# A change to a kernel

A Trainium2 kernel in Tile. Each change is traced through the code before it is run; then its result is given, and at the end why.

## The reference

~~~python
import numpy as np
import jax
import jax.numpy as jnp
def _softmax(x, axis=-1):
    return jax.nn.softmax(x, axis=axis)
def _gelu(x):
    return jax.nn.gelu(x, approximate=True)
def _silu(x):
    return jax.nn.silu(x)
def _sigmoid(x):
    return jax.nn.sigmoid(x)
def _layernorm(x, axis=-1, eps=1e-05):
    m = jnp.mean(x, axis=axis, keepdims=True)
    v = jnp.var(x, axis=axis, keepdims=True)
    return (x - m) / jnp.sqrt(v + eps)
def _scatter_add(tgt, idx, src, axis=0):
    return tgt.at[idx].add(src)
def _segment_sum(src, seg, n):
    return jax.ops.segment_sum(src, seg, n)
kernel_name = 'mk_gnn_ffn_d1_gnn_r8_190ec1'
def setup_inputs(seed: int=0):
    np.random.seed(seed)
    _w = jnp.asarray
    def _rec_inputs():
        import jax
        import jax.numpy as jnp
        _gk = jax.random.key(seed)
        x = -0.0002117 + 1 * jax.random.normal(jax.random.fold_in(_gk, 1), (12500, 256), jnp.float32)
        _s = jax.random.randint(jax.random.fold_in(_gk, 2), (100000,), 0, 12500, jnp.int32)
        _d = jax.random.randint(jax.random.fold_in(_gk, 3), (100000,), 0, 12500, jnp.int32)
        _loop = jnp.arange(12500, dtype=jnp.int32)
        src = jnp.concatenate([_s, _d, _loop])
        dst = jnp.concatenate([_d, _s, _loop])
        _o = jnp.argsort(dst, stable=True)
        src = src[_o]
        dst = dst[_o]
        edge_weight = jax.random.uniform(jax.random.fold_in(_gk, 12), (212500,), jnp.float32, 0.0, 1)
        return (x, src, dst, edge_weight)
    x, src, dst, edge_weight = _rec_inputs()
    def _L0_gnn_setup():
        import jax, jax.numpy as jnp
        import numpy as np
        N = 12500
        E = 400000
        F = 256
        EPS = 1e-05
        def _spmm_plus_eye(rows, cols, vals, X):
            msgs = vals[:, None] * X[cols]
            agg = jax.ops.segment_sum(msgs, rows, num_segments=N)
            return agg + X
        def _batchnorm_relu(x, gamma, beta):
            mean = jnp.mean(x, axis=0)
            var = jnp.mean(jnp.square(x - mean), axis=0)
            xn = (x - mean) * jax.lax.rsqrt(var + EPS)
            return jax.nn.relu(xn * gamma + beta)
        key = jax.random.key(seed)
        k1, k2, k3, k4, k5, k6 = jax.random.split(key, 6)
        stdv = 1.0 / np.sqrt(F)
        return {'feature': jax.random.normal(k1, (N, F), dtype=jnp.float32), 'rows': jax.random.randint(k2, (E,), 0, N, dtype=jnp.int32), 'cols': jax.random.randint(k3, (E,), 0, N, dtype=jnp.int32), 'vals': jax.random.uniform(k4, (E,), dtype=jnp.float32), 'W1': jax.random.uniform(k5, (F, F), jnp.float32, -stdv, stdv), 'W2': jax.random.uniform(k6, (F, F), jnp.float32, -stdv, stdv), 'gamma': jnp.ones((F,), jnp.float32), 'beta': jnp.zeros((F,), jnp.float32)}
    _L0_gnn_all = _L0_gnn_setup()
    _L0_gnn_in = {k: v for k, v in _L0_gnn_all.items() if k in ('W1', 'W2', 'gamma', 'beta')}
    del _L0_gnn_all
    def _L0_ffn_setup():
        import jax, jax.numpy as jnp
        import numpy as np
        NUM_EXPERTS = 8
        TOP_K = 2
        B, S, D = (8, 1024, 256)
        def _moe(tokens, router_w, w1, b1, w2, b2):
            N = tokens.shape[0]
            E = router_w.shape[0]
            logits = tokens.astype(jnp.float32) @ router_w.astype(jnp.float32).T
            probs = jax.nn.softmax(logits, axis=-1)
            rw, re = jax.lax.top_k(probs, TOP_K)
            if TOP_K > 1:
                rw = rw / jnp.maximum(rw.sum(-1, keepdims=True), 1e-12)
            rw = rw.astype(tokens.dtype)
            combine = jnp.zeros((N, E), tokens.dtype).at[jnp.arange(N)[:, None], re].set(rw)
            out = tokens
            for e in range(E):
                h = jax.nn.gelu(tokens @ w1[e] + b1[e], approximate=False)
                y = h @ w2[e] + b2[e]
                out = out + combine[:, e:e + 1] * y
            return out
        key = jax.random.key(seed)
        ks = jax.random.split(key, 4)
        scale = 1.0 / np.sqrt(D).astype(np.float32)
        return {'input_embeddings': jax.random.normal(ks[0], (B, S, D), jnp.float32), 'router_w': jax.random.normal(ks[1], (NUM_EXPERTS, D), jnp.float32) * scale, 'w1': jax.random.normal(ks[2], (NUM_EXPERTS, D, D), jnp.float32) * scale, 'b1': jnp.zeros((NUM_EXPERTS, D), jnp.float32), 'w2': jax.random.normal(ks[3], (NUM_EXPERTS, D, D), jnp.float32) * scale, 'b2': jnp.zeros((NUM_EXPERTS, D), jnp.float32)}
    _L0_ffn_all = _L0_ffn_setup()
    _L0_ffn_in = {k: v for k, v in _L0_ffn_all.items() if k in ('router_w', 'w1', 'b1', 'w2', 'b2')}
    del _L0_ffn_all
    return {'x': x, 'src': src, 'dst': dst, 'edge_weight': edge_weight, 'L0_gnn_W1': _L0_gnn_in['W1'], 'L0_gnn_W2': _L0_gnn_in['W2'], 'L0_gnn_gamma': _L0_gnn_in['gamma'], 'L0_gnn_beta': _L0_gnn_in['beta'], 'L0_ffn_router_w': _L0_ffn_in['router_w'], 'L0_ffn_w1': _L0_ffn_in['w1'], 'L0_ffn_b1': _L0_ffn_in['b1'], 'L0_ffn_w2': _L0_ffn_in['w2'], 'L0_ffn_b2': _L0_ffn_in['b2']}
def reference(x, src, dst, edge_weight, L0_gnn_W1, L0_gnn_W2, L0_gnn_gamma, L0_gnn_beta, L0_ffn_router_w, L0_ffn_w1, L0_ffn_b1, L0_ffn_w2, L0_ffn_b2):
    import jax
    import jax.numpy as jnp
    def _L0_gnn_ref(feature, rows, cols, vals, W1, W2, gamma, beta):
        import jax, jax.numpy as jnp
        import numpy as np
        N = 12500
        E = 400000
        F = 256
        EPS = 1e-05
        def _spmm_plus_eye(rows, cols, vals, X):
            msgs = vals[:, None] * X[cols]
            agg = jax.ops.segment_sum(msgs, rows, num_segments=N)
            return agg + X
        def _batchnorm_relu(x, gamma, beta):
            mean = jnp.mean(x, axis=0)
            var = jnp.mean(jnp.square(x - mean), axis=0)
            xn = (x - mean) * jax.lax.rsqrt(var + EPS)
            return jax.nn.relu(xn * gamma + beta)
        support = feature @ W1
        out = _spmm_plus_eye(rows, cols, vals, support)
        out = _batchnorm_relu(out, gamma, beta)
        out = _spmm_plus_eye(rows, cols, vals, out @ W2)
        return out
    def _L0_ffn_ref(input_embeddings, router_w, w1, b1, w2, b2):
        import jax, jax.numpy as jnp
        import numpy as np
        NUM_EXPERTS = 8
        TOP_K = 2
        B, S, D = (8, 1024, 256)
        def _moe(tokens, router_w, w1, b1, w2, b2):
            N = tokens.shape[0]
            E = router_w.shape[0]
            logits = tokens.astype(jnp.float32) @ router_w.astype(jnp.float32).T
            probs = jax.nn.softmax(logits, axis=-1)
            rw, re = jax.lax.top_k(probs, TOP_K)
            if TOP_K > 1:
                rw = rw / jnp.maximum(rw.sum(-1, keepdims=True), 1e-12)
            rw = rw.astype(tokens.dtype)
            combine = jnp.zeros((N, E), tokens.dtype).at[jnp.arange(N)[:, None], re].set(rw)
            out = tokens
            for e in range(E):
                h = jax.nn.gelu(tokens @ w1[e] + b1[e], approximate=False)
                y = h @ w2[e] + b2[e]
                out = out + combine[:, e:e + 1] * y
            return out
        b, s, d = input_embeddings.shape
        tokens = input_embeddings.reshape(b * s, d)
        return _moe(tokens, router_w, w1, b1, w2, b2).reshape(b, s, d)
    x = x + _L0_gnn_ref(_layernorm(x, axis=-1), src, dst, edge_weight, L0_gnn_W1, L0_gnn_W2, L0_gnn_gamma, L0_gnn_beta)
    x = x + _L0_ffn_ref(_layernorm(x, axis=-1)[None], L0_ffn_router_w, L0_ffn_w1, L0_ffn_b1, L0_ffn_w2, L0_ffn_b2)[0]
    return x
_drawn_inputs = setup_inputs
def setup_inputs(seed=0):
    import zlib
    import numpy as np
    out = dict(_drawn_inputs(seed))
    spreads = {'L0_gnn_gamma': (1.0, 0.2),
     'L0_gnn_beta': (0.0, 0.1),
     'L0_ffn_b1': (0.0, 0.675),
     'L0_ffn_b2': (0.0, 0.457)}
    factors = {}
    for name, (base, spread) in spreads.items():
        noise = np.random.default_rng([zlib.crc32(name.encode()), seed]).standard_normal(out[name].shape)
        drawn = base * np.exp(spread * noise) if base else spread * noise
        out[name] = jnp.asarray(drawn.astype(out[name].dtype))
    for name, factor in factors.items():
        out[name] = (out[name] * factor).astype(out[name].dtype)
    return out
~~~

## The kernel

This version passes the check below. Parts that the changes do not touch are left out, as marked.

~~~python
from contextlib import ExitStack
import concourse.bass as bass
import concourse.tile as tile
from concourse import mybir
from concourse.bass import ds
from concourse.masks import make_identity
from concourse._compat import with_exitstack
F32 = mybir.dt.float32
BF16 = mybir.dt.bfloat16
I32 = mybir.dt.int32
U16 = mybir.dt.uint16
AF = mybir.ActivationFunctionType
ALU = mybir.AluOpType
AX = mybir.AxisListType
PSUM = bass.MemoryType.PSUM
DRAM = bass.MemoryType.DRAM
P = 128
# ... lines 18 to 36 left out
):
    nc = tc.nc
    N, F = x.shape
    E = src.shape[0]
    NX = router_w.shape[0]
    KF = F // P
    NT = (N + P - 1) // P
    LAST = N - (NT - 1) * P
    G = 4
    groups = [(g, min(G, NT - g)) for g in range(0, NT, G)]
    EC = E // P
# ... lines 48 to 56 stand in the diff
    def rows(t):
        return LAST if t == NT - 1 else P
    cpool = ctx.enter_context(tc.tile_pool(name="const", bufs=1))
    accp = ctx.enter_context(tc.tile_pool(name="accp", bufs=1))
    dpool = ctx.enter_context(tc.tile_pool(name="dram", bufs=1, space=DRAM))
    class List:
        def __init__(self, name, slots, edges, down=False, joint=False):
            self.name, self.size, self.down, self.joint = name, slots * P * P, down, joint
            share = edges / E
            self.mean = (E - N) * share / N
            if joint:
                self.quads = [self.quad(g0, n) for g0, n in groups]
                self.WB = max(q[3] for q in self.quads)
            else:
                self.WB = self.blocks(0)
            self.NSB = int(N * share + 3 * (N * share) ** 0.5) // P + 2
            self.NEXT = NT * (1 + joint)
            self.NOV = self.size // P + self.NEXT
            self.OC = (self.NOV + P - 1) // P
            self.FRONT = P * joint
            self.PAD = (max(self.WB, self.NSB) + 1) * P
            self.edges = dpool.tile([self.FRONT + self.size + self.PAD, 3], I32, name=f"list{name}")
            self.ovrow = dpool.tile([P * self.OC, 2], I32, name=f"ovrow{name}")
            self.ovrel = dpool.tile([P * self.OC, 1], F32, name=f"ovrel{name}")
            self.NS = len(groups) if joint else NT
            self.starts = cpool.tile([1, self.NS + 1], I32, name=f"starts{name}")
            self.selfs = cpool.tile([1, 2], I32, name=f"selfs{name}")
            self.nover = cpool.tile([1, 1], I32, name=f"nover{name}")
        def blocks(self, t):
            mean = self.mean * rows(t)
            return int((mean + 2.5 * mean ** 0.5 + P - 1) // P)
        def quad(self, g0, n):
            tiles = list(range(g0, g0 + n))
            if self.down:
                tiles.reverse()
            lo, hi, a = [], [], 0.0
            for t in tiles:
                b = a + self.mean * rows(t)
                lo.append(max(0, int((a - 3.2 * a ** 0.5) // P)))
                hi.append(int((b + 3.2 * b ** 0.5 + P - 1) // P))
# ... lines 97 to 104 stand in the diff
    iota_all = cpool.tile([P, G * P], F32, name="iota_all")
    nc.gpsimd.iota(iota_all, pattern=[[1, G * P]], base=0, channel_multiplier=0,
                   allow_small_or_imprecise_dtypes=True)
    iota_row = iota_all[:, :P]
# ... lines 109 to 119 left out
    wg2 = cpool.tile([P, KF, F], F32, name="wg2")
    gam = cpool.tile([P, KF], F32, name="gam")
    bet = cpool.tile([P, KF], F32, name="bet")
    acc = accp.tile([P, NT, F], F32, name="acc")
    acc_flat = acc.rearrange("p t f -> p (t f)")
    accT = acc.rearrange("p t (k c) -> p k t c", k=KF)
    tab1 = dpool.tile([N, F], F32, name="tab1")
# ... lines 127 to 141 left out
    def layernorm(pool, z, y, n):
        mv = pool.tile([P, G, 2], F32, name="mv")
        for c in range(n):
            st = pool.tile([P, nc.vector.BN_STATS_DIM], F32, name="bnst")
            nc.vector.bn_stats(st, y[:, c, :])
            nc.vector.bn_aggr(mv[:, c, :], st)
        rstd = pool.tile([P, G], F32, name="rstd")
# ... lines 149 to 162 left out
    def beyond(lst, table):
        with tc.tile_pool(name="ovp", bufs=1) as op, \
                tc.tile_pool(name="ps_v", bufs=1, space=PSUM) as pso:
# ... lines 166 to 194 left out
        at = pool.tile([P, 2, n], I32, name=f"sat{n}")
# ... lines 196 to 201 left out
    def self_beyond(lst):
        with tc.tile_pool(name="slp", bufs=1) as op, \
                tc.tile_pool(name="ps_v", bufs=1, space=PSUM) as pso:
            n = nc.values_load(lst.selfs[0:1, 0:1], min_val=0, max_val=E // P + 1)
            with tc.For_i(0, n, 1):
                at = nc.values_load(lst.selfs[0:1, 1:2], engines=(mybir.EngineType.SP,), min_val=0,
                                    max_val=lst.FRONT + lst.size)
                win = op.tile([P, 1, 3], I32, name="win")
                nc.sync.dma_start(win[:, 0, :], lst.edges[ds(at, P), :])
                rt = self_rows(op, win, 1)
                ps = pso.tile([P, NT], F32, name="ps")
                self_block(op, rt[:, 0, :], rt[:, 1, :], win[:, 0, 2:3].bitcast(F32), ps, True, True)
                nc.vector.tensor_tensor(selfw, selfw, ps, op=ALU.add)
                nc.vector.tensor_single_scalar(lst.selfs[:, 1:2], lst.selfs[:, 1:2], P, op=ALU.add)
    def window(pool, lst, t):
        nb = lst.blocks(t)
        if t % 14 == 0:
            m = min(14, NT - t)
            _, at = nc.values_load_multi_w_load_instructions(
# ... lines 221 to 227 left out
    WB = LM.WB
    def spmm(pools, lst, table, turn, beside=None):
        wp, gp, slp, psg = pools
# ... lines 231 to 237 left out
        def prepare(k):
# ... lines 239 to 241 left out
            if j == 0:
                ready(t)
                rel = wp.tile([P, WB], F32, name="rel")
                nb = lst.blocks(t)
# ... lines 246 to 265 left out
        at = 0
# ... lines 267 to 280 left out
    def spmm4(pools, lst, table, turn, beside=None):
        rp, wp, gp, slp, psg, ring = pools
# ... lines 283 to 285 left out
        def load(q):
            if q >= len(groups) or q in raws:
                return
            nb = lst.quads[q][3]
            if q % 14 == 0:
                m = min(14, len(groups) - q)
                _, lst.at = nc.values_load_multi_w_load_instructions(
                    lst.starts[0:1, q:q + m], engines=(mybir.EngineType.SP,), min_val=0,
                    max_val=lst.FRONT + lst.size)
            raw = rp.tile([WQ, P, 3], I32, name="raw")
            nc.sync.dma_start(raw[:nb], lst.edges[ds(lst.at[q % 14], nb * P), :]
                              .rearrange("(b p) r -> b p r", p=P))
            raws[q] = raw
        def turned(q):
            if q >= len(groups) or q in wins:
                return
            nb = lst.quads[q][3]
# ... lines 303 to 313 left out
        def prepare(k):
# ... lines 315 to 317 left out
            tiles, lo, hi, nb = lst.quads[q]
# ... lines 319 to 327 left out
        def step(k):
            q, b = todo[k]
            tiles, lo, hi, nb = lst.quads[q]
# ... lines 331 to 344 left out
            for t, l, h in zip(tiles, lo, hi):
# ... lines 346 to 360 left out
                if b == h - 1:
                    if not left:
                        m = min(2, g0 + len(tiles) - pair)
                        pend.append((k + LAG, lambda v=(pair, ps, m): turn.done(*v)))
        at = 0
        for q, (g0, n) in enumerate(groups):
            between = turn(g0)
            m = lst.quads[q][3]
            done = 0
            for i in range(m):
                while pend and pend[0][0] <= at:
                    pend.pop(0)[1]()
                step(at)
                at += 1
                while done * m < len(between) * (i + 1):
                    between[done]()
                    done += 1
                if beside:
# ... lines 379 to 387 stand in the diff
                stack.enter_context(tc.tile_pool(name="gat", bufs=12)),
                stack.enter_context(tc.tile_pool(name="sel", bufs=11)),
                stack.enter_context(tc.tile_pool(name="ps_g", bufs=2, space=PSUM)), ring)
    def pools_of(stack):
        return (stack.enter_context(tc.tile_pool(name="win", bufs=6)),
                stack.enter_context(tc.tile_pool(name="gat", bufs=12)),
                stack.enter_context(tc.tile_pool(name="sel", bufs=12)),
                stack.enter_context(tc.tile_pool(name="ps_g", bufs=2, space=PSUM)))
    first_product = ctx.enter_context(ExitStack())
    ep = first_product.enter_context(tc.tile_pool(name="edges", bufs=1))
    wg1 = ep.tile([P, KF, F], F32, name="wg1")
    recp = first_product.enter_context(tc.tile_pool(name="rec", bufs=2))
    SMAX = 4 * P
    smask = ep.tile([P, SMAX], U16, name="smask")
    sheld = ep.tile([P, SMAX], F32, name="sheld")
# ... lines 403 to 409 stand in the diff
        return 0.1 + 0.00104 * n
    def size(ap):
        n = 1
        for d in ap.shape[1:]:
            n *= d
        return n
    def shaped(t, at, ap):
# ... lines 417 to 420 left out
        return t.rearrange(f"p ({' '.join(names)}) -> p {' '.join(names)}",
                           **dict(zip(names, ap.shape[1:])))
    class Part:
        def __init__(self, name, slots, c0, sign):
            self.name, self.n, self.c0, self.sign = name, slots, c0, sign
            self.keys = [ep.tile([P, P, slots], F32, name=f"key{name}{i}") for i in range(2)]
            self.wts = ep.tile([P, P, slots], F32, name=f"wts{name}")
            self.row = ep.tile([P, slots * P], I32, name=f"row{name}")
            self.mask = ep.tile([P, slots * P // 2], U16, name=f"mask{name}")
            self.held = ep.tile([P, slots * P // 2], F32, name=f"held{name}")
            self.lt = ep.tile([P, NT + 2], F32, name=f"lt{name}")
            self.cur = 0
            self.beside = None
            top = (slots - 1).bit_length()
            self.where = list(range(slots)) + [None] * ((1 << top) - slots)
        def load(self, queues):
            flat = "p c s -> p (c s)"
            to_w = self.wts.rearrange(flat)
            to_d = self.keys[1].rearrange(flat).bitcast(I32)
            n = min(EC - self.c0, self.n * P)
            if n < self.n * P:
                nc.vector.memset(self.row[:, n:], NT * P)
                nc.vector.memset(to_d[:, n:], 0)
                nc.vector.memset(to_w[:, n:], 0.0)
            for q, to, of in zip(queues, (self.row, to_d, to_w), (src, dst, edge_weight)):
                q.dma_start(to[:, :n],
                            of[:EC * P].rearrange("(p c) -> p c", p=P)[:, self.c0:self.c0 + n])
                if n < self.n * P and REST:
                    q.dma_start(to[:REST, n:n + 1], of[EC * P:E].rearrange("(p c) -> p c", c=1))
        def make_keys(self):
            flat = "p c s -> p (c s)"
            n = self.n * P
            k0, k1 = (k.rearrange(flat) for k in self.keys)
            t, d = k0.bitcast(I32), k1.bitcast(I32)
            nc.vector.tensor_tensor(t, self.row, d, op=ALU.is_equal)
            yield cost(n)
            nc.vector.tensor_single_scalar(t, t, 14, op=ALU.logical_shift_left)
            yield cost(n)
            nc.vector.tensor_tensor(self.row, self.row, t, op=ALU.bitwise_or)
            yield cost(n)
            nc.vector.tensor_scalar(t, self.row, 14, KEY, op0=ALU.logical_shift_left,
                                    op1=ALU.bitwise_or)
            yield cost(n)
            nc.vector.tensor_tensor(d, d, t, op=ALU.bitwise_or)
            yield cost(n)
            nc.vector.tensor_scalar(k0, k1, sgn, self.sign, op0=ALU.mult, op1=ALU.mult)
            yield cost(n)
            nc.vector.tensor_copy(self.row.bitcast(F32), self.row)
            yield cost(n)
        def count(self, t):
            nc.scalar.activation(junk[:, :self.n * P], self.row.bitcast(F32), AF.Sign,
                                 bias=thr[:, t:t + 1], accum_out=less[:, t:t + 1])
        def counted(self, ring):
            nc.vector.memset(less[:, 0:1], float(self.n * P))
            pc = ring.tile([P, 4, P], F32, name="pt")[:, 0, :NT + 2]
            nc.tensor.matmul(pc, ones, less, start=True, stop=True)
            yield 1.0
            nc.vector.tensor_scalar(self.lt, pc, -0.5, 0.5 * self.n * P * P, op0=ALU.mult,
                                    op1=ALU.add)
            yield 0.3
    def exchange(p, views):
        at, todo = 0, []
        for (ka, kb), (oa, ob), (wa, wb) in zip(views(p.keys[p.cur]), views(p.keys[1 - p.cur]),
                                                views(p.wts)):
            todo.append((ka, kb, oa, ob, wa, wb, shaped(p.mask, at, ka), shaped(p.held, at, ka)))
            at += size(ka)
# ... lines 487 to 493 stand in the diff
                nc.scalar.copy(k2, kb)
                moved.append((ka, k2, oa, ob, wa, wb, m, h, w2))
                at += size(ka)
# ... lines 497 to 502 left out
        for ka, kb, oa, ob, wa, wb, m, h, w2 in todo:
            c = cost(size(ka))
            if not p.beside:
# ... lines 506 to 528 left out
    def runs(items, most=4):
        out = []
        for it in items:
            if out and out[-1][2] < most:
                first, step, m = out[-1]
# ... lines 534 to 543 left out
    def exchange_slots(prs):
        for pa, pb in sorted({(a[0].name, b[0].name) for a, b in prs}):
            mine = [(a, b) for a, b in prs if (a[0].name, b[0].name) == (pa, pb)]
            qa, qb = mine[0][0][0], mine[0][1][0]
            for f, d, m in runs([(a[1], b[1]) for a, b in mine]):
                ka, kb = every(qa.keys[qa.cur], f[0], d[0], m), every(qb.keys[qb.cur], f[1], d[1], m)
                wa, wb = every(qa.wts, f[0], d[0], m), every(qb.wts, f[1], d[1], m)
                mk, h, kh = shaped(smask, 0, ka), shaped(sheld, 0, ka), shaped(skhel, 0, ka)
                c = cost(size(ka))
                nc.scalar.copy(h, wa)
                nc.vector.tensor_copy(kh, ka)
                yield c
                nc.vector.tensor_tensor(mk, ka, kb, op=ALU.is_gt)
                yield c
                nc.vector.tensor_tensor(ka, ka, kb, op=ALU.min)
                yield c
                nc.vector.tensor_tensor(kb, kh, kb, op=ALU.max)
                yield c
                nc.vector.copy_predicated(wa, mk, wb)
                yield 2 * c
                nc.vector.copy_predicated(wb, mk, h)
                yield 2 * c
    def slot_step(where, j, low):
        prs = []
        for i in range(len(where)):
            if i >> j & 1:
                continue
            a, b = where[i], where[i + (1 << j)]
            if a is not None and b is not None:
                prs.append((a, b))
            elif (a is None) != (b is None):
                one = a if b is None else b
                where[i], where[i + (1 << j)] = (None, one) if low(i) else (one, None)
        return prs
    def swap(p, ring, negate=None):
        for word, t in ((0, p.keys[p.cur]), (1, p.wts)):
            for b in range(0, p.n, 4):
                n = min(4, p.n - b)
                pt = ring.tile([P, 4, P], F32, name="pt")
                for s in range(n):
                    nc.tensor.transpose(pt[:, s, :], t[:, :, b + s], ident)
                pt, to = pt[:, :n, :].rearrange("p s c -> p c s"), t[:, :, b:b + n]
                if negate is None or word:
                    nc.scalar.copy(to, pt)
                else:
                    for view, scale in negate(b, n):
                        nc.scalar.activation(view(to), view(pt), AF.Copy, scale=scale)
# ... lines 591 to 607 left out
    def row_to_slot(b, n):
        parts = []
# ... lines 610 to 614 left out
    def slot_signs(flip):
        def parts(b, n):
# ... lines 617 to 623 left out
    SWAP = 5.0
    def network(p, ring):
# ... lines 626 to 632 left out
        where, top = p.where, (p.n - 1).bit_length()
        for k in range(LG + 1, 2 * LG + top + 1):
            r = k - 2 * LG
            if r < 0:
                swap(p, ring, row_bits(k - LG - 1))
            elif r == 0:
                swap(p, ring, row_to_slot)
            else:
                swap(p, ring, slot_signs({where[i] for i in range(1 << top) if where[i] is not None
                                          and ((i >> (r - 1)) ^ (i >> r if r < top else 0)) & 1}))
            yield SWAP
            for j in reversed(range(r)):
                prs = slot_step(where, j, lambda i: r < top and i >> r & 1)
                yield from exchange_slots([((p, a), (p, b)) for a, b in prs])
                yield "step"
            for j in reversed(range(min(LG, k - LG))):
                yield from exchange(p, bit(j))
                yield "step"
            swap(p, ring)
            yield SWAP
# ... lines 653 to 677 stand in the diff
            t = p.keys[1 - p.cur].bitcast(I32)[:, :, s]
            rec = recp.tile([P, P, 3], I32, name="rec")
            nc.scalar.copy(rec[:, :, 2].bitcast(F32), p.wts[:, :, s])
            nc.vector.tensor_scalar(t, k, 14, 2 * SELF - 1, op0=ALU.logical_shift_right,
                                    op1=ALU.bitwise_and)
            yield cost(P)
            if lst.joint:
                nc.vector.tensor_scalar(rec[:, :, 0], k, SELF - 1, KEY, op0=ALU.bitwise_and,
                                        op1=ALU.bitwise_or)
            else:
                nc.vector.tensor_single_scalar(rec[:, :, 0], k, SELF - 1, op=ALU.bitwise_and)
            yield cost(P)
            nc.vector.tensor_copy(rec[:, :, 1].bitcast(F32), t)
            a = lst.FRONT + i * P * P
            nc.scalar.dma_start(lst.edges[a:a + P * P, :]
                                .rearrange("(p c) r -> p c r", p=P), rec)
            yield cost(P)
    begin = ep.tile([P, NT], F32, name="begin")
    total = ep.tile([P, NT], F32, name="total")
    sb = ep.tile([1, 2], F32, name="sb")
    exi = ep.tile([P, 2 * NT], I32, name="exi")
# ... lines 699 to 705 stand in the diff
    def begins(lst, lt):
        if lst.down:
            nc.vector.tensor_scalar(begin, lt[:, 1:NT + 1], -1.0, float(lst.FRONT + lst.size),
                                    op0=ALU.mult, op1=ALU.add)
            nc.vector.memset(sb[:, 1:2], float(lst.FRONT))
        else:
            nc.vector.tensor_single_scalar(begin, lt[:, :NT], float(lst.FRONT), op=ALU.add)
            nc.vector.tensor_single_scalar(sb[:, 1:2], lt[0:1, NT + 1:], float(lst.FRONT),
                                           op=ALU.add)
        yield 0.4
        if lst.joint:
            first = [q[0][0] for q in lst.quads]
            nc.vector.tensor_copy(lst.starts[:, :WHOLE], begin[0:1, first[0]:WHOLE * G:G])
            if WHOLE < len(groups):
                nc.vector.tensor_copy(lst.starts[:, WHOLE:WHOLE + 1], begin[0:1, first[-1]:first[-1] + 1])
# ... lines 721 to 724 left out
        nc.vector.tensor_scalar(sb[:, 0:1], lt[0:1, NT + 1:], -1.0,
# ... lines 726 to 746 left out
    def beyond_quads(lst):
        lo, hi = cap[:, :NT], cap[:, NT:]
        ends = ojunk[:, :NT]
        yield 0.1
        for t0, t1, step, q in [(c, WHOLE * G, G, 0) for c in range(G)] + \
                [(t, t + 1, 1, len(groups) - 1) for t in range(WHOLE * G, NT)]:
            tiles, l, h, _ = lst.quads[q]
# ... lines 754 to 762 left out
        nc.vector.tensor_tensor(lo, lo, ends, op=ALU.min)
        nc.vector.tensor_tensor(hi, hi, begin, op=ALU.max)
# ... lines 765 to 773 left out
    def offsets(lst):
# ... lines 775 to 789 left out
        OC = lst.OC
# ... lines 791 to 814 left out
    def self_weights(lst, pool, pairs, psl):
        at = nc.values_load(lst.starts[0:1, lst.NS:], engines=(mybir.EngineType.SP,), min_val=0,
                            max_val=lst.FRONT + lst.size)
        win = pool.tile([P, lst.NSB, 3], I32, name=f"swin{lst.name}")
        nc.sync.dma_start(win, lst.edges[ds(at, lst.NSB * P), :].rearrange("(p b) r -> p b r", p=P))
        yield SWAP
        ps = psl.tile([P, NT], F32, name="psl")
        rt = self_rows(pool, win, lst.NSB)
        yield 0.8
        for b in range(lst.NSB):
            self_block(pairs, rt[:, 0, b:b + 1], rt[:, 1, b:b + 1], win[:, b, 2:3].bitcast(F32), ps,
                       b == 0, b == lst.NSB - 1)
            yield 0.7
        nc.vector.tensor_tensor(selfw, selfw, ps, op=ALU.add)
        yield 0.3
    class Beside:
        def __init__(self, *gens):
            self.gens, self.spent, self.allowed = list(gens), 0.0, 0.0
        def give(self, us):
            self.allowed += us
            while self.gens and self.spent < self.allowed:
                for c in self.gens[0]:
                    if c != "step":
                        self.spent += c
                        if self.spent >= self.allowed:
                            break
                else:
                    self.gens.pop(0)
        def rest(self):
            for g in self.gens:
# ... lines 845 to 852 stand in the diff
    ringb = first_product.enter_context(tc.tile_pool(name="ps_b", bufs=2, space=PSUM))
# ... lines 854 to 872 stand in the diff
                nc.scalar.dma_start(l.edges[:l.FRONT, :], zero[:, :3])
        nc.gpsimd.iota(par, pattern=[[0, 2]], base=0, channel_multiplier=1)
        nc.vector.tensor_single_scalar(par[:, 1:2], par[:, 0:1], 1, op=ALU.bitwise_and)
        nc.vector.tensor_copy(sgn, par[:, 1:2])
        nc.vector.tensor_scalar(sgn, sgn, -2.0, 1.0, op0=ALU.mult, op1=ALU.add)
        nc.gpsimd.iota(thr, pattern=[[-P, NT + 2]], base=0, channel_multiplier=0,
                       allow_small_or_imprecise_dtypes=True)
        nc.vector.tensor_single_scalar(thr, thr, 0.5, op=ALU.add)
# ... lines 881 to 886 stand in the diff
            nc.vector.tensor_single_scalar(mean[:, a:b], mean[:, a:b], -1.0 / F, op=ALU.mult)
# ... lines 888 to 894 stand in the diff
        def ln_scale(t):
            nc.scalar.activation(acc[:, t, :], acc[:, t, :], AF.Identity, bias=shift[:, t:t + 1],
# ... lines 897 to 962 stand in the diff
        tp = stack.enter_context(tc.tile_pool(name="aggT", bufs=2))
        pst = stack.enter_context(tc.tile_pool(name="ps_t", bufs=1, space=PSUM))
        pso = stack.enter_context(tc.tile_pool(name="ps_o", bufs=1, space=PSUM))
        aggs, owns = {}, {}
        def own_rows(g0):
            n = min(G, NT - g0)
            own = tp.tile([P, G, F], F32, name="own")
            if g0 + n == NT and LAST < P:
                nc.vector.memset(own[:, n - 1, :], 0.0)
            load_rows(nc.sync, own, tab1, g0, n)
            owns[g0] = own
        def added(t, ps, m):
            agg = ap_.tile([P, 2, F], F32, name="agg")
            nc.vector.tensor_tensor(agg[:, :m, :], ps[:, :m, :], acc[:, t:t + m, :], op=ALU.add)
            for i in range(m):
                aggs[t + i] = agg[:, i, :]
        def project1(g0):
# ... lines 980 to 983 left out
            def begin():
                for k in range(KF):
                    pts.append(pst.tile([P, G * P], F32, name=f"pt{k}"))
                aT.append(tp.tile([P, KF, G * P], F32, name="aT", bufs=1))
            def tr(c):
                agg = aggs[g0 + c]
                nc.vector.scalar_tensor_tensor(agg, owns[g0][:, c, :], selfw[:, g0 + c:g0 + c + 1],
                                               agg, op0=ALU.mult, op1=ALU.add)
# ... lines 992 to 996 left out
            def mm(j):
# ... lines 998 to 1004 left out
                nc.vector.bn_stats(stats[:, j, g0 // G, :], po[:, :V])
            steps.append(begin)
            for c in range(n):
                steps.append(lambda c=c: tr(c))
            for k in range(KF):
                steps.append(lambda k=k: ev(k))
# ... lines 1011 to 1029 stand in the diff
                return []
            if g0 == G:
# ... lines 1032 to 1038 stand in the diff
    first_product.close()
    mp = ctx.enter_context(tc.tile_pool(name="moe_w", bufs=1))
    w1s = mp.tile([P, NX, KF, F], F32, name="w1s")
    nc.scalar.dma_start(w1s, w1.rearrange("e (k p) n -> p e k n", p=P))
    w2s = mp.tile([P, NX, KF, F], F32, name="w2s")
# ... lines 1044 to 1046 left out
    b2s = mp.tile([P, NX, F], F32, name="b2s")
    nc.scalar.dma_start(b2s, b2.rearrange("(o e) f -> o e f", o=1).to_broadcast([P, NX, F]))
    rws = mp.tile([NX, F], F32, name="rws")
# ... lines 1050 to 1053 left out
    with tc.tile_pool(name="bn1", bufs=1) as b1p, \
            tc.tile_pool(name="ps_b", bufs=4, space=PSUM) as psb, tc.manual_schedule():
# ... lines 1056 to 1079 left out
    with ExitStack() as stack, tc.manual_schedule():
        pools = pools_of(stack)
# ... lines 1082 to 1084 left out
        pst = stack.enter_context(tc.tile_pool(name="ps_t", bufs=1, space=PSUM))
# ... lines 1086 to 1113 left out
        def experts(g0):
# ... lines 1115 to 1135 left out
            def route():
# ... lines 1137 to 1146 left out
                pb = small("pb", NX)
# ... lines 1148 to 1157 left out
                for i in range(2):
                    top = tot if i == 0 else small("top")
# ... lines 1160 to 1163 left out
                    first = small("first")
# ... lines 1165 to 1190 left out
            def down(e, c0):
                m = min(2, n - c0)
                py = psy.tile([P, 2, F], F32, name="py")
# ... lines 1194 to 1236 left out
def kernel(**inputs):
# ... lines 1238 to 1244 left out
    for name in _INS:
        a = _np.ascontiguousarray(inputs[name])
        arrays[f"in_{name}_dram"] = a
        args.append(nc.dram_tensor(f"in_{name}_dram", a.shape, _mybir.dt.from_np(a.dtype), kind="ExternalInput").ap())
    for i, (shape, dtype) in enumerate(_OUTS):
        dt = _mybir.dt.from_np(_np.dtype(dtype))
        args.append(nc.dram_tensor(f"out_{i}_dram", shape, dt, kind="ExternalOutput").ap())
# ... lines 1252 to 1256 left out
~~~

## The check

Each version is built for the chip and then run in the instruction-level simulator with its race detector on. The run must end, and the outputs must be finite and agree with the reference within bounds. A version can fail by a data race, a semaphore race, a deadlock, NaN or inf, wrong values, a read of memory that it has not written, or a refusal by the build. The simulator fills memory that was never written with NaN and refuses most reads of bytes that still belong to an earlier tile. Tile gives a tile its slot at its first write; tiles of one tag take their slots in the order in which the code first writes them, while other ready work may be reordered; a deadlock over slots is found when the kernel is built.

## Change 1, to the kernel above

~~~diff
--- before.py
+++ after.py
@@ -48,9 +48,9 @@
     REST = E - EC * P
     LG = P.bit_length() - 1
     NB = (EC + (REST > 0) + P - 1) // P
-    NBB = 1 << (NB.bit_length() - 1)
-    NBA = NB - NBB
-    assert 0 < NBA and NBA * P <= EC
+    LAST_TWO = NB // 3
+    SLOTS = [(NB - 2 * LAST_TWO) // 2, (NB - 2 * LAST_TWO + 1) // 2, LAST_TWO, LAST_TWO]
+    assert SLOTS[0] > 1 and (NB - 1) * P <= EC
     KEY = 0x20000000
     SELF = 1 << 14
     assert NT * P < SELF
@@ -97,8 +97,8 @@
                 a = b
             nb = int((a + 3.0 * a ** 0.5 + P - 1) // P)
             return tiles, lo, [min(h, nb) for h in hi], nb
-    LA = List("a", NBA, NBA * P * P, down=True, joint=True)
-    LB = List("b", NBB, E - NBA * P * P, joint=True)
+    lists = [List(name, n, min(n * P * P, E - sum(SLOTS[:i]) * P * P), down=i in (1, 2), joint=True)
+             for i, (name, n) in enumerate(zip("abcd", SLOTS))]
     LM = List("m", NB, E)
     ident = cpool.tile([P, P], F32, name="ident")
     make_identity(nc, ident)
@@ -379,9 +379,9 @@
                     beside()
         for _, f in pend:
             f()
-    WQ = max(LA.WB, LB.WB)
+    WQ = max(lst.WB for lst in lists)
     SELW = max(sum(l <= b < h for l, h in zip(lo, hi))
-               for lst in (LA, LB) for _, lo, hi, nb in lst.quads for b in range(nb))
+               for lst in lists for _, lo, hi, nb in lst.quads for b in range(nb))
     def pools4_of(stack, ring):
         return (stack.enter_context(tc.tile_pool(name="raw", bufs=2)),
                 stack.enter_context(tc.tile_pool(name="win", bufs=2)),
@@ -403,7 +403,7 @@
     skhel = ep.tile([P, SMAX], F32, name="skhel")
     thr = ep.tile([P, NT + 2], F32, name="thr")
     less = ep.tile([P, NT + 2], F32, name="less")
-    junk = ep.tile([P, NBB * P], BF16, name="junk")
+    junk = ep.tile([P, max(SLOTS) * P], BF16, name="junk")
     sgn = ep.tile([P, 1], F32, name="sgn")
     par = ep.tile([P, 2], I32, name="par")
     def cost(n):
@@ -487,7 +487,7 @@
         p.cur = 1 - p.cur
         if p.beside:
             names = ("opk", "opw", "oph")
-            ops = [p.beside.tile([P, p.n * P // 2], F32, name=n) for n in names]
+            ops = [p.beside.tile([P, max(SLOTS) * P // 2], F32, name=n) for n in names]
             at, moved = 0, []
             for ka, kb, oa, ob, wa, wb, m, h in todo:
                 k2, w2, h = (shaped(t, at, ka) for t in ops)
@@ -653,25 +653,29 @@
             for j in reversed(range(LG)):
                 yield from exchange(p, bit(j))
                 yield "step"
-    def merge(pb, pa, ring, where):
-        n = len(pb.where)
-        where += [(pb, s) for s in pb.where] + [None if s is None else (pa, s) for s in pa.where]
-        where += [None] * (2 * n - len(where))
-        swap(pa, ring, lambda b, n: [(lambda t: t, -1.0)])
-        yield SWAP
-        swap(pb, ring)
-        yield SWAP
+    def merge(first, second, turned, ring, where):
+        half = 1 << (max(len(first), len(second)) - 1).bit_length()
+        where += [None] * (half - len(first)) + first + second + [None] * (half - len(second))
+        parts = []
+        for p, _ in first + second:
+            if p not in parts:
+                parts.append(p)
+        for p in parts:
+            swap(p, ring, (lambda b, n: [(lambda t: t, -1.0)]) if p in turned else None)
+            yield SWAP
         for j in reversed(range(len(where).bit_length() - 1)):
-            yield from exchange_slots(slot_step(where, j, lambda i: True))
+            yield from exchange_slots(slot_step(where, j, lambda i: False))
         for j in reversed(range(LG)):
-            for p in (pa, pb):
+            for p in parts:
                 yield from exchange(p, bit(j))
-        for p in (pa, pb):
+        for p in parts:
             swap(p, ring)
             yield SWAP
         for j in reversed(range(LG)):
-            for p in (pa, pb):
+            for p in parts:
                 yield from exchange(p, bit(j))
+    def in_order(where):
+        return [w for w in where if w is not None]
     def decode(lst, order):
         for i, (p, s) in enumerate(order):
             k = p.keys[p.cur].bitcast(I32)[:, :, s]
@@ -699,7 +703,7 @@
     cap, ext, oend, off, step_, ones_t, ojunk = (
         ep.tile([P, 2 * NT], F32, name=n)
         for n in ("cap", "ext", "oend", "off", "step_", "ones_t", "ojunk"))
-    OCX = max(lst.OC for lst in (LA, LB, LM))
+    OCX = max(lst.OC for lst in (*lists, LM))
     WHOLE = NT // G
     oix, ot, oo = (ep.tile([P, OCX], F32, name=n) for n in ("oix", "ot", "oo"))
     ovi = ep.tile([P, OCX, 2], I32, name="ovi")
@@ -845,8 +849,13 @@
                 for _ in g:
                     pass
             self.gens = []
-    pa = Part("a", NBA, 0, -1.0)
-    pb = Part("b", NBB, NBA * P, 1.0)
+    parts = [Part(lst.name, n, sum(SLOTS[:i]) * P, -1.0 if lst.down else 1.0)
+             for i, (lst, n) in enumerate(zip(lists, SLOTS))]
+    def listed(i):
+        p, lst = parts[i], lists[i]
+        yield from p.counted(ringb)
+        yield from begins(lst, p.lt)
+        yield from decode(lst, [(p, s) for s in in_order(p.where)])
     slp = first_product.enter_context(tc.tile_pool(name="selfp", bufs=1))
     sap = first_product.enter_context(tc.tile_pool(name="selfs", bufs=2))
     psl = first_product.enter_context(tc.tile_pool(name="ps_l", bufs=1, space=PSUM))
@@ -854,19 +863,20 @@
     pools = pools4_of(first_product, ringb)
     with ExitStack() as stack, tc.tile_pool(name="ln", bufs=1) as lp, tc.manual_schedule():
         ringa = stack.enter_context(tc.tile_pool(name="ps_a", bufs=3, space=PSUM))
-        pa.load((nc.sync, nc.scalar, nc.sync))
+        parts[0].load((nc.sync, nc.scalar, nc.sync))
         if LAST < P:
             nc.vector.memset(acc[:, NT - 1, :], 0.0)
-        pb.load((nc.scalar, nc.scalar, nc.scalar))
+        for p in parts[1:]:
+            p.load((nc.scalar, nc.scalar, nc.scalar))
         for g0, n in groups:
             load_rows(nc.sync, acc[:, g0:g0 + n, :], x, g0, n)
         nc.sync.dma_start(wg1, gnn_w1.rearrange("(k p) n -> p k n", p=P))
         nc.sync.dma_start(wg2, gnn_w2.rearrange("(k p) n -> p k n", p=P))
         nc.sync.dma_start(gam, gamma.rearrange("(k p) -> p k", p=P))
         nc.sync.dma_start(bet, beta.rearrange("(k p) -> p k", p=P))
-        zero = lp.tile([P, max(l.PAD for l in (LA, LB, LM)) * 3 // P], I32, name="zero")
+        zero = lp.tile([P, max(l.PAD for l in (*lists, LM)) * 3 // P], I32, name="zero")
         nc.gpsimd.memset(zero, 0)
-        for l in (LA, LB, LM):
+        for l in (*lists, LM):
             nc.scalar.dma_start(l.edges[l.FRONT + l.size:, :].rearrange("(p b) r -> p (b r)", p=P),
                                 zero[:, :l.PAD * 3 // P])
             if l.FRONT:
@@ -881,6 +891,8 @@
         nc.vector.memset(thr[:, NT + 1:], 0.5 - SELF)
         lnj = lp.tile([P, F], F32, name="lnj")
         mean, rstd, shift = (lp.tile([P, NT], F32, name=n) for n in ("mean", "rstd", "shift"))
+        TA = NT * 3 // 8
+        lnv = lp.tile([P, NT - TA, 2], F32, name="lnv")
         def ln_sum(t):
             nc.scalar.activation(lnj, acc[:, t, :], AF.Identity, accum_out=mean[:, t:t + 1])
         def ln_mean(a, b):
@@ -888,7 +900,13 @@
         def ln_square(t):
             nc.scalar.activation(lnj, acc[:, t, :], AF.Square, bias=mean[:, t:t + 1],
                                  accum_out=rstd[:, t:t + 1])
+        def ln_stats(t):
+            st = lp.tile([P, nc.vector.BN_STATS_DIM], F32, name="lnst")
+            nc.vector.bn_stats(st, acc[:, t, :])
+            nc.vector.bn_aggr(lnv[:, t - TA, :], st)
         def ln_rstd():
+            nc.vector.tensor_single_scalar(mean[:, TA:], lnv[:, :, 0], -1.0, op=ALU.mult)
+            nc.vector.tensor_single_scalar(rstd[:, TA:], lnv[:, :, 1], float(F), op=ALU.mult)
             nc.scalar.activation(rstd, rstd, AF.Sqrt, bias=eps, scale=1.0 / F)
             nc.vector.reciprocal(rstd, rstd)
             nc.vector.tensor_tensor(shift, mean, rstd, op=ALU.mult)
@@ -897,66 +915,69 @@
                                  scale=rstd[:, t:t + 1])
         def ln_store(g0, n):
             store_rows(nc.sync, tab1, acc[:, g0:g0 + n, :], g0, n)
-        side = []
-        half = NT // 2
-        for a, b in ((0, half), (half, NT)):
-            side += [lambda t=t: ln_sum(t) for t in range(a, b)]
-            side.append(lambda a=a, b=b: ln_mean(a, b))
-            side += [lambda t=t: ln_square(t) for t in range(a, b)]
+        side = [lambda t=t: ln_sum(t) for t in range(TA)]
+        side.append(lambda: ln_mean(0, TA))
+        side += [lambda t=t: ln_square(t) for t in range(TA)]
+        for i, t in enumerate(range(TA, NT)):
+            side.insert(i * (len(side) - 1) // (NT - TA), lambda t=t: ln_stats(t))
         side.append(ln_rstd)
         for g0, n in groups:
             side += [lambda t=t: ln_scale(t) for t in range(g0, g0 + n)]
             side.append(lambda g0=g0, n=n: ln_store(g0, n))
-        side += [lambda t=t: pa.count(t) for t in range(1, NT + 2)]
-        top = (NBA - 1).bit_length()
+        side += [lambda t=t: parts[0].count(t) for t in range(1, NT + 2)]
+        top = (SLOTS[0] - 1).bit_length()
         steps = (2 * LG + top) * (2 * LG + top + 1) // 2
-        back = Beside(pb.make_keys(), network(pb, ringb))
-        for c in pa.make_keys():
+        work = [Beside(p.make_keys(), network(p, ringb)) for p in parts]
+        for c in parts[0].make_keys():
             pass
         at, done = 0, 0
-        for c in network(pa, ringa):
+        for c in network(parts[0], ringa):
             if c == SWAP:
-                back.give(4.0)
+                work[1].give(3.0)
             if c == "step":
                 at += 1
                 while done * steps < len(side) * at:
                     side[done]()
                     done += 1
-        for _ in pa.counted(ringa):
-            pass
-        for _ in begins(LA, pa.lt):
-            pass
-        for _ in decode(LA, [(pa, s) for s in pa.where if s is not None]):
+        for _ in listed(0):
             pass
         stack.close()
-        pb.beside = stack.enter_context(tc.tile_pool(name="ps_k", bufs=1, space=PSUM))
-        counts = [lambda t=t: pb.count(t) for t in range(1, NT + 2)]
-        every_ = [0]
-        def count_rest():
-            while counts:
-                counts.pop(0)()
-            yield 0.0
-        back.gens[:0] = [offsets(LA)]
-        back.gens += [count_rest(), pb.counted(ringb), begins(LB, pb.lt),
-                      decode(LB, [(pb, s) for s in pb.where]),
-                      offsets(LB), self_weights(LA, slp, sap, psl)]
-        def beside():
-            every_[0] += 1
-            if every_[0] % 5 == 0 and counts:
-                counts.pop(0)()
-            back.give(1.05)
+        beside_ps = stack.enter_context(tc.tile_pool(name="ps_k", bufs=1, space=PSUM))
+        for p in parts[1:]:
+            p.beside = beside_ps
         def turn(g0):
             return []
         def added_first(t, ps, m):
             nc.vector.tensor_tensor(acc[:, t:t + m, :], ps[:, :m, :], acc[:, t:t + m, :], op=ALU.add)
         turn.done = added_first
-        spmm4(pools, LA, tab1, turn, beside)
-        back.rest()
-    pb.beside = None
-    self_beyond(LA)
-    self_beyond(LB)
-    beyond(LA, tab1)
-    beyond(LB, tab1)
+        RATE = (1.1, 1.05, 0.95)
+        for i in range(3):
+            counts = [lambda t=t: parts[i + 1].count(t) for t in range(1, NT + 2)]
+            turns = [0]
+            blocks = sum(q[3] for q in lists[i].quads)
+            def count_rest():
+                while counts:
+                    counts.pop(0)()
+                yield 0.0
+            now = work[i + 1]
+            now.gens[:0] = [offsets(lists[i])]
+            now.gens += [count_rest(), listed(i + 1)]
+            if i == 2:
+                now.gens += [offsets(lists[3])] + [self_weights(lst, slp, sap, psl)
+                                                   for lst in lists[:3]]
+            def beside():
+                turns[0] += 1
+                if counts and turns[0] * (NT + 1) * 5 > (NT + 1 - len(counts)) * blocks * 4:
+                    counts.pop(0)()
+                now.give(RATE[i])
+            spmm4(pools, lists[i], tab1, turn, beside)
+            now.rest()
+    for p in parts:
+        p.beside = None
+    for lst in lists:
+        self_beyond(lst)
+    for lst in lists:
+        beyond(lst, tab1)
     stats = accp.tile([P, KF, len(groups), nc.vector.BN_STATS_DIM], F32, name="stats")
     with ExitStack() as stack, tc.manual_schedule():
         ap_ = stack.enter_context(tc.tile_pool(name="agg", bufs=3))
@@ -1011,19 +1032,26 @@
             for j in range(KF):
                 steps.append(lambda j=j: mm(j))
             return steps
-        where = []
-        def merged():
-            nc.vector.tensor_tensor(pb.lt, pb.lt, pa.lt, op=ALU.add)
-            yield 0.3
-            yield from begins(LM, pb.lt)
+        low, high, where = [], [], []
+        def merges():
+            pa, pb, pc, pd = parts
+            first, second, third, fourth = (in_order([s if s is None else (p, s) for s in p.where])
+                                            for p in parts)
+            yield from merge(first, second, (pa,), ringb, low)
+            yield from merge(third, fourth, (pc,), ringb, high)
+            yield from merge(in_order(low), in_order(high), (pa, pb), ringb, where)
+            for p in parts[1:]:
+                nc.vector.tensor_tensor(pa.lt, pa.lt, p.lt, op=ALU.add)
+            yield 0.7
+            yield from begins(LM, pa.lt)
             yield from offsets(LM)
-            yield from decode(LM, [w for w in where if w is not None])
-        back = Beside(merge(pb, pa, ringb, where), merged())
-        selfb = Beside(self_weights(LB, slp, sap, psl))
+            yield from decode(LM, in_order(where))
+        back = Beside(merges())
+        selfb = Beside(self_weights(lists[3], slp, sap, psl))
         def beside():
             selfb.give(1.0)
             if not selfb.gens:
-                back.give(0.5)
+                back.give(0.55)
         def turn(g0):
             own_rows(g0)
             if not g0:
@@ -1032,7 +1060,7 @@
                 selfb.rest()
             return project1(g0 - G)
         turn.done = added
-        spmm4(pools, LB, tab1, turn, beside)
+        spmm4(pools, lists[3], tab1, turn, beside)
         back.rest()
         for s in project1(groups[-1][0]):
             s()
~~~

### Trace

1. Hunks in order.
   - Slot split: `SLOTS` replaces NBA/NBB.
   - Four joint lists `a`..`d`, with `down=i in (1, 2)`.
   - WQ/SELW are taken over `lists`. `junk` and the opk/opw/oph PSUM tiles are sized by `max(SLOTS)`.
   - `merge` is rewritten, `in_order` is new, OCX runs over all lists.
   - Four `Part`s and `listed`. Loads and `zero` loop over them.
   - Layernorm sums are split between ScalarE and VectorE at `TA`, through `lnv` and `lnst`.
   - The first phase sorts part 0 and gives spare time to `work[1]`. A loop of three `spmm4` calls follows, with counts and side work in `beside`.
   - `self_beyond` and `beyond` run over all lists.
   - `merges` does three merges and sums `lt`. The last `spmm4` uses `lists[3]`.

2. Sizes. E = 212500, so EC = 1660, REST = 20, and NB = 1788//128 = 13. LAST_TWO = 4 and SLOTS = [2, 3, 4, 4]. The asserts hold: 2 > 1 and 12·128 = 1536 ≤ 1660. Part d has c0 = 1152 and n = min(508, 512) = 508, so its tail is filled by the memsets and the 20 rest edges go to column 508. The other parts are full. List d gets min(65536, 212500 − 147456) = 65044 edges. Every edge lies in exactly one part.

3. Space. The slots total 13 before and after. `ops` tiles are 256 fp32 = 1 KiB, one bank each, against 512 fp32 before. `junk` halves; `lnv` is 62·2·4 = 496 B. Growth is small, so no sum is needed.

4. Does the valley-shaped merge sort? Part a has sign +1 and ascends in key. Turning it gives −key descending, and b holds −key ascending. Nones at both ends act as +inf, because `lambda i: False` picks `(one, None)`.
   - Merge 1: [N,N,a0,a1,b0,b1,b2,N]. After j=2: [b0,b1,a0,a1,N,N,b2,N]. After j=1: b2 at 4. The final order is b0,b1,a0,a1,b2.
   - Merge 2: c is turned to +key descending and d ascends, giving +key ascending.
   - Merge 3: half = 8 with three Nones in front; a and b are turned to +key descending, and c,d ascend. At j=3 the pairs are (b0,c3),(b1,d0),(a0,d1),(a1,d2),(b2,d3).
   - The end order has 13 entries, c0,c1,c2,b0,b1,a0,a1,b2,d0,d1,d2,c3,d3, in ascending key, as LM (not `down`) needs.
   - The (b,d) pairs (1,0),(2,3) have steps 1 and 3; `every` is left out, so its slice is not judged.

5. Layernorm. TA = 98·3//8 = 36. Tiles 0..35 use sums, tiles 36..97 use `ln_stats`. The inserts go to positions below the end of `side`, before `side.append(ln_rstd)`, so each `lnv` column is written before it is read. The mean is negated and the variance multiplied by F, matching `scale=1.0 / F`. This place closes on the append order.

6. Is `less` shared unsafely among parts? `count` writes columns 1..99, and `counted` reads all of them after `count_rest`. The next part's counts are created only after `now.rest()` has issued that matmul. Tile tracks that access, so it is safe.

7. Does `count` see converted rows? It reads `self.row.bitcast(F32)`. Those bits become floats only at the last line of `make_keys`: `nc.vector.tensor_copy(self.row.bitcast(F32), self.row)`. Before it, `row` holds int32 integers, at first the raw row numbers from `load`.
   - Part 0: `for c in parts[0].make_keys(): pass` runs first. Good.
   - Part 1: `work[1].give(3.0)` at each SWAP of part 0's network. Its make_keys costs 7·(0.1 + 0.00104·384) ≈ 3.5, so the second give at the latest finishes it. Good.
   - Part 2: `work[2]` receives nothing in the first phase and nothing at i = 0, where `now = work[1]`. At i = 1 its gens are [offsets, make_keys, network, count_rest, listed]. None has begun when `spmm4` starts.

8. First trip at i = 1. `beside` makes turns = 1 with len(counts) = 99 = NT+1. The test is 1·99·5 = 495 > 0·blocks·4 = 0, so it pops `parts[2].count(1)`, and only afterwards runs `now.give(RATE[i])`. So count(1) is issued before any of part c's make_keys. Tile keeps program order of write after read, so ScalarE reads the unconverted integers.

9. The numbers. Integers up to 12500, read as fp32, are subnormals near zero. The bias is thr[1] = 0.5 − 128 = −127.5, so Sign gives −1 for all. Each partition sums to −512, the ones matmul to −65536, and lt = 32768 + 32768 = 65536. The right value is about 1 % of part c.
   - A few more are spoilt. List b's quads have about 16 blocks, 25 quads, so near 400 turns, and about 0.3 counts pop per turn. Offsets plus make_keys (7·0.63 ≈ 4.4) must be paid from 1.05 per turn, so at least columns 1 and 2 are popped first.
   - At i = 2 the same happens for part 3 through `work[3]`.

10. Does equality selection in the products hide it? For list c, a stretched tile 0 range may be partly absorbed by the overflow blocks, whose lines are left out. For LM it is not absorbed. `merges` adds `p.lt` into `pa.lt`, so lt[1] is about 130000 too large (c and d). `begins(LM, pa.lt)` takes `begin = lt[:, :NT] + FRONT`, so tile 1's window starts far from its edges, at other rows. Tile 0's stretched range only selects tile 0's rows. Rows 128..255 of the second product then lose their messages. Starts stay under size 212992, so the loads stay in bounds.

11. Remaining places. `counts`, `turns` and `i` are bound late but used within their own trip. `p.beside` is cleared before merging. `self_weights(lists[3])` follows `listed(3)`. These close.

12. Weighing. The early count is certain on every schedule, because it is set by the Python issue order of `beside`. It yields finite but misplaced starts, with no unordered access and no unwritten read. The forecast is wrong values in the output, most surely from tile 1 of the second graph product.

Verdict before the run: it gives wrong values (chance of passing: 6 in 100).

### Result

The version gave wrong values.

~~~text
output 0 (12500, 256): relative error 1.754e-01 (under 2e-2 is asked for); farthest at (535, 241): 2.14825701713562 for 18.323169708251953
~~~

## Trying a fix

Steps 7 to 10 found it. Row 535 of the message lies in tile 4, so 2.148 for 18.323 likely comes from a spoilt start in column 4. Counting must wait until the part's conversion is issued; a flag set by `make_keys` covers parts 2 and 3.

~~~diff
--- before.py
+++ after.py
@@ -432,4 +432,5 @@
             self.cur = 0
             self.beside = None
+            self.made = False
             top = (slots - 1).bit_length()
             self.where = list(range(slots)) + [None] * ((1 << top) - slots)
@@ -467,4 +468,5 @@
             yield cost(n)
             nc.vector.tensor_copy(self.row.bitcast(F32), self.row)
+            self.made = True
             yield cost(n)
         def count(self, t):
@@ -968,5 +970,6 @@
             def beside():
                 turns[0] += 1
-                if counts and turns[0] * (NT + 1) * 5 > (NT + 1 - len(counts)) * blocks * 4:
+                if (counts and parts[i + 1].made
+                        and turns[0] * (NT + 1) * 5 > (NT + 1 - len(counts)) * blocks * 4):
                     counts.pop(0)()
                 now.give(RATE[i])
~~~

The flag turns true only after the converting copy is issued, so every count reads floats and Tile orders it behind that write. Late counts catch up one per turn, and `count_rest` issues any remainder before `counted`. No tile or semaphore is added. The remaining risk is a second fault hidden by the wrong starts, in the three merges or in the left-out `every` and `runs`; the recounted slot orders speak against it. Chance of passing: 88 in 100.

The patched version passed the check.

The run confirms that the outputs agree once the flag holds back the counts; the patched version was not run on a chip. The patch cures the fault, since the converting copy is now issued before any count of parts 1 to 3, and part 0 was already safe. It gives up only the first turns as places for counts. That `lt[4]` was spoilt is not shown. At 400 blocks column 4 of part c pops on turn 10 with 9.45 granted, and whether the converting copy is issued by then rests on the cost of `offsets`, whose lines are left out.

## Why change 1 failed

The rule comes from the code: the Python issue order fixes which value `row` has when `count` reads it, and the accesses stay ordered, so no race is reported. In the original kernel `back.give(4.0)` during part a's network ran `pb.make_keys` before any `pb.count`. A chip would compute the same wrong counts (not run there).

The trace in hindsight. The forecast was right. Steps 7 and 8 decided it, and both hold: `work[2]` is untouched before its `spmm4`, and the pop precedes the give. Column 2 pops on turn 4 (1980 > 1600 at 400 blocks) with 3.15 granted against about 4.4 for `make_keys`. Step 10's account of which rows suffer rests on left-out window and overflow lines, and its expectation of tile 1 is not confirmed, since the message names only the farthest element. The patched version keeps the merges, the layernorm split and the shared `less`, so the doubts closed in steps 4 to 6 hold in this check.

To carry over. When side work is interleaved by a time budget and a buffer is converted in place, check for every part that the converting instruction is issued before the first reader that expects the converted values; a part whose generator has not been started yet is the case to run by hand.
